# A change to a kernel

A Trainium2 kernel in raw Bass. Each change is traced through the code before it is run; then its result is given, and at the end why.

## The inputs

From the reference program:

~~~python
kernel_name = 'mk_decoder_preln_d1_seqx_r8_d90bc3'
~~~

The reference program's inputs, by name, type and shape:

~~~text
x: float32 [64, 64, 128]
ctx_1024: float32 [64, 64, 128]
L0_attn_W_DQ: float32 [128, 32]
L0_attn_b_DQ: float32 [32]
L0_attn_W_UQ: float32 [32, 1024]
L0_attn_b_UQ: float32 [1024]
L0_attn_W_DKV: float32 [128, 32]
L0_attn_b_DKV: float32 [32]
L0_attn_W_UK: float32 [32, 1024]
L0_attn_b_UK: float32 [1024]
L0_attn_W_UV: float32 [32, 1024]
L0_attn_b_UV: float32 [1024]
L0_attn_W_QR: float32 [32, 256]
L0_attn_b_QR: float32 [256]
L0_attn_W_KR: float32 [128, 32]
L0_attn_b_KR: float32 [32]
L0_attn_W_O: float32 [1024, 128]
L0_attn_b_O: float32 [128]
L0_xattn_Wg: float32 [128, 8]
L0_xattn_bg: float32 [8]
L0_xattn_W1: float32 [8, 128, 512]
L0_xattn_b1: float32 [8, 512]
L0_xattn_W2: float32 [8, 512, 128]
L0_xattn_b2: float32 [8, 128]
L0_ffn_gate_w: float32 [32, 128]
L0_ffn_gate_bias: float32 [32]
L0_ffn_w_gate: float32 [32, 64, 128]
L0_ffn_w_up: float32 [32, 64, 128]
L0_ffn_w_down: float32 [32, 128, 64]
L0_ffn_sh_gate: float32 [128, 128]
L0_ffn_sh_up: float32 [128, 128]
L0_ffn_sh_down: float32 [128, 128]
~~~

## The kernel

This version passes the check below. Parts that the changes do not touch are left out, as marked.

~~~python
import math
from contextlib import ExitStack
import concourse.bass as bass
from concourse import mybir
F32 = mybir.dt.float32
F32R = mybir.dt.float32r
U32 = mybir.dt.uint32
I32 = mybir.dt.int32
ALU = mybir.AluOpType
ACT = mybir.ActivationFunctionType
AX = mybir.AxisListType
ds = bass.ds
P = 128
T, D = 4096, 128
NT = T // P
ST = 512
NS = T // ST
TPS = ST // P
S = 64
SPT = P // S
H, DK, DC, DR = 8, 128, 32, 32
QR = DC + 1
KV = DC + DR
HP = H // 2
KR = S + QR
E1, F1 = 8, 512
FB = F1 // P
NC1 = E1 * FB
NBK = (2 * T + E1 * (ST - 1)) // ST
NCB = NBK * FB
E2, I2 = 32, 64
NP2 = E2 // 2
NC2 = NP2 + 1
GR, GE, TOPG = 8, 4, 4
NG = NC2 // 4 * 3 + 1
NP = 6
RAWS = 8
TURN = {28: (0,), 29: (1,), 30: (2,), 31: (3,), 32: (4,), 33: (5, 6), 34: (7, 8), 35: (9,), 36: (10,), 37: (11, 12)}
# ... lines 39 to 45 stand in the diff
HALVED = NBK - FULLS
HALF_TO = HALF_FROM + 2 * HALVED - 1
def width(b):
    return HALF if HALF_FROM <= b < HALF_TO and (b - HALF_FROM) % 2 == 0 else ST
SCALE2 = 2.5
EPS = 1e-5
HEAD = dict(xn=((-12, 0), (-11, 1), (-9, 2), (-9, 3)), xT=((-7, 0),), xh=((-6, 0),), xl=((-6, 0),), kv=((-5, 0),),
            cq=((-5, 0),), kvS=((-4, 0),), cqS=((-3, 0),), kvlo=((-4, 0),),
# ... lines 54 to 59 stand in the diff
NV = NT - 3
NQ = 4
CTX = dict(turn=(-6, -4, -3, -2), copy=(-4, -3, -2, -1), product=(-3, -2, -1, 0), read=(-2, -1, 0, 1), back=(1, 2))
PARTS = ((0, 4), (4, 8), (8, 16), (16, 32))
def head_steps(n, names):
    return [(name, (n - offset) // TPS, part) for name in names for offset, part in HEAD[name]
            if (n - offset) % TPS == 0 and 0 <= (n - offset) // TPS < NS]
SM_SCALE = 1.0 / math.sqrt(DK + DR)
HUGE = 1e30
LAG1, NB1, WB, XB, BB = 4, 6, 3, 3, 6
LAG2, RB2, CB2, TB2 = 5, 4, 11, 8
FAST, GROWN = 3, (8, 10)
SPLIT, HB2, HALVES = 2, 4, range(5, 17)
BEHIND, EARLY = 8, 5
SC = 4
BG = 2
NBG = NP2 // BG
SLOTS = dict(cmbA=-3, cmbB=-3, paggr=-2, prstd=-2, pnb=0, pxn=1, pxT_ps=3, pxT=3, fxl=4, lg=6, lgS=6, back=7, sc=8, rt_a=9,
             rt_b=10, rt_c=11, rt_d=12, c_ps=19, cT=19, accS=13, tp=14, x2=14)
FIRST = dict(cmbA=4, cmbB=4, paggr=4, pnb=5, pxn=6, pxT_ps=8, pxT=8, fxl=9, lg=10, lgS=10, back=11, sc=11, rt_a=12, rt_b=13,
             rt_c=14, rt_d=15, c_ps=19, cT=19)
def steps_at(i, p):
    steps = [(name, 1) for name, s in FIRST.items() if divmod(s, NC2) == (i, p)]
    return steps + [(name, j) for name, s in SLOTS.items() if name not in ("accS", "tp", "x2")
                    for j in [i + 1 - s // NC2] if s % NC2 == p and 2 <= j < NS]
def weighted_at():
    steps, done = {}, 0
    for n in range(NS * NC2):
        left = NS * NC2 - 1 - n
        last = max(1, done, n + 1 - min(BEHIND, left))
        steps[n], done = range(done, last), last
    assert done == NS * NC2
    return steps
def down_at():
    steps = {n: [] for n in range(NS * NC2 + LAG2)}
    for n, some in weighted_at().items():
        for m in some:
            steps[n + FAST + sum(m >= at for at in GROWN)].append(m)
    assert FAST + len(GROWN) == LAG2
    return steps
def halved_at():
    steps, k = {}, 0
    for n, some in weighted_at().items():
        here = [m for m in some if m % NC2 in HALVES and 1 <= m // NC2 < NS - 1]
        steps[n + SPLIT] = [(m, k + i) for i, m in enumerate(here)]
        k += len(here)
    return steps
class Chain:
    def __init__(self, eng, sem, per=0):
        self.eng, self.sem, self.per, self.base, self.k = eng, sem, per, 0, 0
    def round(self, j):
        self.base, self.k = j * self.per, 0
    def done(self, ins):
        self.k += 1
        ins.then_inc(self.sem, 1)
        self.eng.wait_ge(self.sem, self.base + self.k)
    def end(self):
        assert self.k == self.per, (self.k, self.per)
def decoder_kernel(nc, x, ctx_in, W_DQ, b_DQ, W_UQ, b_UQ, W_DKV, b_DKV, W_UK, b_UK, W_UV, b_UV, W_QR, b_QR,
                   W_KR, b_KR, W_O, b_O, Wg, bg, W1, b1, W2, b2, gate_w, gate_bias, w_gate, w_up, w_down,
                   sh_gate, sh_up, sh_down, out):
    def tiles(ap):
        return ap.rearrange("b s d -> (b s) d").rearrange("(t p) d -> p t d", p=P)
    def row(ap):
        return ap.rearrange("(o n) -> o n", o=1)
    def col(ap):
        return ap.rearrange("(n o) -> n o", o=1)
    x_v, out_v, ctx_v = tiles(x), tiles(out), tiles(ctx_in)
    xs = nc.dram_tensor("x_sorted", ((NBK + SPARE) * ST, D), F32, kind="Internal").ap()
    ys = nc.dram_tensor("y_sorted", ((NBK + SPARE) * ST, D), F32, kind="Internal").ap()
    cs = nc.dram_tensor("c_rows", (NS, E2, ST), F32, kind="Internal").ap()
    xs_v, ys_v = (z.rearrange("(b p t) d -> b p t d", p=P, t=TPS) for z in (xs, ys))
    with ExitStack() as stack:
        def allocator(st):
            return lambda name, shape, dt=F32: st.enter_context(nc.sbuf_tensor(name, shape, dt))
        sb = allocator(stack)
        bank = [stack.enter_context(nc.psum_tensor(f"bank{i}", [P, 512], F32)) for i in range(4)]
        score_banks = stack.enter_context(nc.psum_tensor("score_banks", [P, 2, 512], F32))
        bank += [score_banks[:, i, :] for i in range(2)]
        pair_banks = stack.enter_context(nc.psum_tensor("pair_banks", [P, 2, 512], F32))
# ... lines 140 to 145 left out
        before = sb("before", [P, GR, GR])
# ... lines 147 to 242 left out
        fxh, fxl = (a(n, [P, 2 * ST], F32R) for n in ("fxh", "fxl"))
        cT = a("cT", [P, P])
        lgS = a("lgS", [P, P])
# ... lines 246 to 317 left out
        F = {n: sem("f2_" + n) for n in (
            "up gate act rc t th tl dn accS tp x2 cmb1 cmb bst pstat prstd pnb pxn pxT_ps fxh xT fxl lg lgS back sc cw c_ps cT "
# ... lines 320 to 467 left out
        def _(pool):
# ... lines 469 to 480 left out
            ch.done(pool.memset(wdq_f[:, S + DC:KR], 0.0))
            biases = [(bkv[r * KV:r * KV + DC, :], col(b_DKV)) for r in range(2)]
            biases += [(bkv[r * KV + DC:(r + 1) * KV, :], col(b_KR)) for r in range(2)]
            biases += [(bq[r * S:r * S + DC, :], col(b_DQ)) for r in range(2)]
            for dst, src in biases:
                pool.dma_start(dst, src).then_inc(s_bias, 16)
            def rstd1(part):
                pool.wait_ge(s_stat, part + 1)
                t = slice(*PARTS[part])
                pool.tensor_tensor(mv1[:, t, 1], mv1[:, t, 1], mhalf[:, t], ALU.pow).then_inc(s_pow, 1)
            rstd1(0)
            rstd1(1)
            pool.wait_ge(s_split, 16 * 4)
            split(wdqh[:, :], wdql[:, :], wdq_f[:, :])
            split(wkvh[:, :], wkvl[:, :], wkv_f[:, :]).then_inc(s_gsplit, 1)
            pool.memset(ones_r[:, :], 1.0).then_inc(s_consts, 1)
            rstd1(2)
            pool.memset(meps[:, :], EPS)
            pool.memset(one[:, :], 1.0)
            pool.memset(vf[:, :, :, :, :], 0.0).then_inc(s_zeros, 1)
            pool.memset(wraw[:, WB - 1, 0, :], 0.0).then_inc(s_zeros, 1)
            pool.iota(rev[:, :], pattern=[[-1, E1]], base=E1, channel_multiplier=0,
                      allow_small_or_imprecise_dtypes=True).then_inc(s_consts, 1)
            ch.done(pool.memset(before[:, :, :], 1.0))
            pool.affine_select(out=before[:, :, :], in_=before[:, :, :], compare_op=ALU.is_gt, fill=0.0,
                               base=0, pattern=[[1, GR], [-1, GR]], channel_multiplier=0).then_inc(s_consts, 1)
            pool.iota(thr[:, :], pattern=[[ST, E1]], base=0, channel_multiplier=0,
                      allow_small_or_imprecise_dtypes=True).then_inc(s_consts, 1)
            pool.iota(blk[:, :], pattern=[[1, NBK + 1]], base=0, channel_multiplier=0,
                      allow_small_or_imprecise_dtypes=True)
            pool.iota(mine[:, :], pattern=[[1, 1]], base=0, channel_multiplier=1,
                      allow_small_or_imprecise_dtypes=True).then_inc(s_consts, 1)
            pool.memset(onesM[:, :], 1.0).then_inc(s_consts, 1)
            ch.done(pool.memset(tri[:, :], 1.0))
            pool.affine_select(out=tri[:, :], in_=tri[:, :], compare_op=ALU.is_gt, fill=0.0, base=0,
                               pattern=[[1, P]], channel_multiplier=-1).then_inc(s_consts, 1)
            def normalise_p(n):
                pool.wait_ge(A["rden"], n + 1)
                at = sm[:, n % NP, :].rearrange("p (h t) -> p h t", h=H)
                pool.tensor_tensor(at, at, rden[:, n % NP, :, :].to_broadcast([P, H, S]), ALU.mult)\
                    .then_inc(A["p"], 1)
            def rstd_pair(m):
                pool.wait_ge(A["eps"], m // 2 + 1)
                at = mva[:, (m - 1) % 8:(m - 1) % 8 + 2, 1]
                pool.tensor_tensor(at, at, mhalf[:, 0:2], ALU.pow).then_inc(A["rstd"], 1)
            def scatter(m):
                pool.wait_ge(A["xs"], m + 1)
                if m == 0:
                    pool.wait_ge(s_pos, 1)
                    pool.wait_ge(s_zero, 32)
                for c in range(2):
                    pool.indirect_dma_start(out=xs, out_offset=bass.IndirectOffsetOnAxis(ap=posi[:, m, c:c + 1], axis=0),
                                            in_=xsb[:, m % SC, :], in_offset=None).then_inc(s_sc[m % SC], 16)
            def router1_positions():
                pool.wait_ge(s_cnt, 1)
                pool.wait_ge(s_base, 1)
                ch.done(pool.tensor_tensor(pa[:, :, :], pa[:, :, :], nbase[:, :].unsqueeze(2).to_broadcast([P, E1, NT]),
                                           ALU.add))
                for c, chosen in enumerate((pick, pick2)):
                    ch.done(pool.tensor_tensor(chosen[:, :, :], pa[:, :, :].rearrange("p e t -> p t e"),
                                               chosen[:, :, :], ALU.mult))
                    ch.done(pool.tensor_tensor(fold[:, :, :], chosen[:, :, 0:4], chosen[:, :, 4:8], ALU.add))
                    ch.done(pool.tensor_tensor(fold[:, :, 0:2], fold[:, :, 0:2], fold[:, :, 2:4], ALU.add))
                    ch.done(pool.tensor_tensor(posf[:, :, c:c + 1], fold[:, :, 0:1], fold[:, :, 1:2], ALU.add))
                pool.tensor_copy(posi[:, :, :], posf[:, :, :]).then_inc(s_pos, 1)
            def add_out_bias(m):
                pool.wait_ge(A["xn"], m + 1)
                xr = x_all[:, m * TPS:(m + 1) * TPS, :]
                pool.tensor_tensor(xr, xr, obb[:, :].unsqueeze(1).to_broadcast([P, TPS, D]), ALU.add).then_inc(A["xo"], 1)
            rstd1(3)
            for n in range(NT + TAIL):
                m = n - LAG["norm"]
                if 0 <= m < NV:
                    normalise_p(m)
                if n == 4:
                    pool.wait_ge(s_N, 2)
                if 4 <= n < 4 + PB:
                    add_out_bias(n - 4)
                if n == 7:
                    router1_positions()
# ... lines 561 to 567 stand in the diff
                    scatter(e + 1)
            def w_high(b, part):
                if part == 0:
                    pool.wait_ge(s_w[b % WB], 48 * (b // WB + 1))
                if part == 0:
                    pool.wait_ge(B["up"], FB * (b - 1))
                if part == 1:
                    pool.wait_ge(B["dn"], FB * (b - 1))
                pool.tensor_scalar((W1h, W2h)[part][:, b % 2, :], wraw[:, b % WB, part, :], 1.0, 0.0, ALU.mult,
                                   ALU.add).then_inc(B[("w1h", "w2h")[part]], 1)
            def w2_low(b):
                pool.wait_ge(B["w2h"], b + 1)
                pool.tensor_tensor(W2l[:, b % 2, :], wraw[:, b % WB, 1, :], W2h[:, b % 2, :].bitcast(F32),
                                   ALU.subtract).then_inc(B["w2l"], 1)
            def w1_low(b):
                pool.wait_ge(B["w1h"], b + 1)
                pool.tensor_tensor(W1l[:, b % 2, :], wraw[:, b % WB, 0, :], W1h[:, b % 2, :].bitcast(F32),
                                   ALU.subtract).then_inc(B["w1l"], 1)
            def stored(count):
                pool.wait_ge(s_y[0], 16 * ((count + 1) // 2))
                pool.wait_ge(s_y[1], 16 * (count // 2))
            def gather(j, t):
                if t == 0 and j == 0:
                    stored(HALF_TO)
                if t == 0 and j == 2:
                    stored(NBK)
                if j >= 2 and t == 0:
                    pool.wait_ge(F["cmb"], TPS + 2 * (j - 2))
                for c in range(2):
                    pool.indirect_dma_start(
                        out=yg[:, j % 2, t, c, :], out_offset=None, in_=ys,
                        in_offset=bass.IndirectOffsetOnAxis(ap=posi[:, j * TPS + t, c:c + 1], axis=0))\
                        .then_inc(s_yg0[t] if j == 0 else s_yg[j % 2][t // 2], 16)
            def rstd(j):
                pool.wait_ge(F["pstat"], j + 1)
                pool.tensor_tensor(mvp[:, :, 1], mvp[:, :, 1], meps[:, :], ALU.add).then_inc(F["prstd"], 1)
                pool.wait_ge(F["prstd"], 2 * j + 1)
                pool.tensor_tensor(mvp[:, :, 1], mvp[:, :, 1], mhalf[:, 0:TPS], ALU.pow).then_inc(F["prstd"], 1)
            def combine(j, h):
                pool.wait_ge(s_yg[j % 2][h], 64 * ((j + 1) // 2))
                t = slice(j * TPS + 2 * h, j * TPS + 2 * h + 2)
                for c in range(2):
                    for u in (2 * h, 2 * h + 1):
                        ch.done(pool.tensor_scalar(yg[:, j % 2, u, c, :], yg[:, j % 2, u, c, :],
                                                   wts[:, j * TPS + u, c:c + 1], 0.0, ALU.mult, ALU.add))
                    ins = pool.tensor_tensor(x_all[:, t, :], x_all[:, t, :], yg[:, j % 2, 2 * h:2 * h + 2, c, :], ALU.add)
                    if c == 0:
                        ch.done(ins)
                ins.then_inc(F["cmb"], 1)
            for b in range(2, NBK):
                w_high(b, 0)
                w1_low(b)
                if 0 <= b - FIRST_AT["gather"] < 2:
                    gather(0, b - FIRST_AT["gather"])
                if b == FIRST_AT["gather"] + 2:
                    gather(0, 3)
                w_high(b, 1)
                w2_low(b)
                if b == FIRST_AT["gather"] + 1:
                    gather(0, 2)
                if b == FIRST_AT["rstd"]:
                    rstd(0)
            pool.wait_ge(s_eb, 2)
            first_stores = [pool.value_load(needed[0:1, k:k + 1], min_val=16 * (E1 // 2), max_val=16 * ((NBK + 1 - k) // 2))
                            for k in range(2)]
            for k in range(2):
                pool.wait_ge(s_y[k], first_stores[k])
                pool.tensor_tensor(turn[:, k:k + 1], mhalf[:, 0:1], mhalf[:, 0:1], ALU.mult)
            for t in range(TPS):
                gather(1, t)
            for h in range(2):
                combine(1, h)
            rstd(1)
            for i in range(NS):
                for p in range(NC2):
                    for name, j in steps_at(i, p):
                        if name == "prstd":
                            rstd(j)
                    if i + 2 < NS and p % 2 == 0 and p < 8:
                        gather(i + 2, p // 2)
# ... lines 648 to 650 left out
        def _(act):
# ... lines 652 to 805 left out
            def normalise(j):
                act.wait_ge(F["pnb"], j + 1)
                act.wait_ge(F["pxT_ps"], j)
# ... lines 809 to 812 left out
            def prep_x(j):
                act.wait_ge(F["pxT_ps"], j + 1)
                copy(fxh[:, (j % 2) * ST:(j % 2 + 1) * ST], prep_bank(j)[:, :]).then_inc(F["fxh"], 1)
                if j >= 1:
                    copy(xTt[:, :], bank[7][:, :]).then_inc(F["xT"], 1)
            def prep_lg(j):
                act.wait_ge(F["lg"], j + 1)
                copy(lgS[:, :], prep_bank(j)[:, 0:P]).then_inc(F["lgS"], 1)
            def prep_sc(j):
                act.wait_ge(F["back"], j + 1)
                act.activation(scores[:, :, :], prep_bank(j)[:, P:P + TPS * E2].rearrange("p (t e) -> p t e", t=TPS),
                               ACT.Sigmoid).then_inc(F["sc"], 1)
# ... lines 825 to 829 left out
            for n in range(NCB + LAG1):
# ... lines 831 to 835 left out
                for name, prep in (("pxT", prep_x), ("lgS", prep_lg), ("sc", prep_sc)):
                    if (b, c) == FIRST_AT[name]:
# ... lines 838 to 871 left out
            for i in range(NS):
                for p in range(NC2):
# ... lines 874 to 876 left out
                    for name, j in steps_at(i, p):
                        if name == "pxn":
                            normalise(j)
                        if name == "pxT":
                            prep_x(j)
                        if name == "lgS":
                            prep_lg(j)
                        if name == "sc":
# ... lines 885 to 893 left out
        def _(dve):
# ... lines 895 to 1080 left out
            def needed_ranks():
# ... lines 1082 to 1086 left out
            def needed_pieces():
# ... lines 1088 to 1092 left out
            def needed_slots():
# ... lines 1094 to 1275 left out
            def low_x(j):
                dve.wait_ge(F["fxh"], j + 1)
                dve.wait_ge(F["xT"], j + 1)
                at = slice((j % 2) * ST, (j % 2 + 1) * ST)
                tt(fxl[:, at], prep_bank(j)[:, :], fxh[:, at].bitcast(F32), ALU.subtract).then_inc(F["fxl"], 1)
# ... lines 1281 to 1283 left out
                tt(xr, xr, bank[7][:, :].rearrange("p (t d) -> p t d", t=TPS), ALU.add).then_inc(F["x2"], 1)
            def route_groups(j):
                dve.wait_ge(F["sc"], j + 1)
                pc.done(tt(sb_s[:, :, :], scores[:, :, :], gbias[:, :].unsqueeze(1).to_broadcast([P, TPS, E2]), ALU.add))
                v = sb_s[:, :, :].rearrange("p t (g e) -> p (t g) e", e=GE)
                tt(pairs[:, :, 0:3], v[:, :, 0:3], v[:, :, 1:4], ALU.add)
                tt(pairs[:, :, 3:5], v[:, :, 0:2], v[:, :, 2:4], ALU.add)
                pc.done(tt(pairs[:, :, 5:6], v[:, :, 0:1], v[:, :, 3:4], ALU.add))
                pc.done(dve.tensor_reduce(gsc[:, :, :].rearrange("p t g -> p (t g)"), pairs[:, :, :], AX.X, ALU.max))
            def route_rank(j):
                for t in range(TPS):
                    ins = dve.max(gtop[:, t, :], gsc[:, t, :])
                pc.done(ins)
                pc.done(dve.memset(gtop[:, :, TOPG:8], HUGE))
                apart(dve)
                for t in range(TPS):
                    ins = dve.match_replace(grep[:, t, :], gtop[:, t, :], gsc[:, t, :], -HUGE)
                pc.done(ins)
                pc.done(tt(grep[:, :, :], grep[:, :, :], gsc[:, :, :], ALU.not_equal))
                pc.done(tt(msk[:, :, :].rearrange("p t (g e) -> p (t g) e", e=GE),
                           sb_s[:, :, :].rearrange("p t (g e) -> p (t g) e", e=GE),
                           grep[:, :, :].rearrange("p t g -> p (t g)").unsqueeze(2).to_broadcast([P, TPS * GR, GE]),
                           ALU.mult))
            def route_experts(j):
                apart(dve)
                for t in range(TPS):
                    ins = dve.max(top8[:, t, :], msk[:, t, :])
                pc.done(ins)
                apart(dve)
                for t in range(TPS):
                    ins = dve.match_replace(rep[:, t, :], top8[:, t, :], msk[:, t, :], -HUGE)
                pc.done(ins)
            def route_weights(j):
                pc.done(tt(rep[:, :, :], rep[:, :, :], msk[:, :, :], ALU.not_equal))
                pc.done(tt(rep[:, :, :], rep[:, :, :], scores[:, :, :], ALU.mult))
                pc.done(dve.tensor_reduce(csum[:, :, :], rep[:, :, :], AX.X, ALU.add))
                pc.done(ts(csum[:, :, :], csum[:, :, :], 1e-20, None, ALU.add))
                pc.done(dve.reciprocal(csum[:, :, :], csum[:, :, :]))
                if j >= 1:
                    dve.wait_ge(F["c_ps"], j)
                dve.scalar_tensor_tensor(cw[:, :, :], rep[:, :, :], SCALE2,
                                         csum[:, :, :].to_broadcast([P, TPS, E2]), ALU.mult, ALU.mult)\
                    .then_inc(F["cw"], 1)
            prep = dict(cmbA=lambda j: row_statistics(j, 0), cmbB=lambda j: row_statistics(j, 1), paggr=aggregate, pnb=negated_mean,
                        fxl=low_x, rt_a=route_groups, rt_b=route_rank, rt_c=route_experts, rt_d=route_weights)
            def gated(n):
                dve.wait_ge(F["act"], n + 1)
                dve.wait_ge(F["up"], n + 1)
                if n >= CB2:
                    dve.wait_ge(F["t"], n - CB2 + 1)
                tt(rc_s[:, n % CB2, :], r_s[:, n % RB2, :], bank[3 + n % 3][:, :], ALU.mult).then_inc(F["rc"], 1)
            def weighted(n):
                i, p = n // NC2, n % NC2
                if n >= TB2:
                    dve.wait_ge(F["dn"], n - TB2 + 1)
                dve.wait_ge(F["rc"], n + 1)
                if p == 0:
                    dve.tensor_copy(t_s[:, n % TB2, :], rc_s[:, n % CB2, :]).then_inc(F["t"], 1)
                    return
                if (p - 1) % BG == 0:
                    g = (p - 1) // BG
                    dve.wait_ge(s_bc[g % 4], 32 * (i * NBG // 4 + g // 4 + 1))
                tt(t_s[:, n % TB2, :], rc_s[:, n % CB2, :], bcb[:, p - 1, :], ALU.mult).then_inc(F["t"], 1)
            def combine_first(t):
                dve.wait_ge(s_yg0[t], 32)
                for c in range(2):
                    if c == 1:
                        dve.wait_ge(F["cmb1"], t + 1)
                    xr = x_all[:, t, :]
                    dve.scalar_tensor_tensor(xr, yg[:, 0, t, c, :], wts[:, t, c:c + 1], xr, ALU.mult, ALU.add)\
                        .then_inc(F[("cmb1", "cmb")[c]], 1)
                dve.wait_ge(F["cmb"], t + 1)
                dve.bn_stats(st6p[:, t, :], x_all[:, t, :]).then_inc(F["bst"], 1)
                dve.wait_ge(F["bst"], t + 1)
                ins = dve.bn_aggr(mvp[:, t, :], st6p[:, t, :])
                if t == TPS - 1:
                    ins.then_inc(F["pstat"], 1)
            def normalise_first():
                negated_mean(0)
                for t in range(TPS):
# ... lines 1364 to 1386 stand in the diff
                    continue
                if c == 2 and b + 1 < NBK:
                    sorted_low(b + 1)
                dve.wait_ge(B["r"], n + 1)
                at = slice(0, width(b))
                tt(h1l[:, n % NB1, at], gate_bank1(n)[:, at], h1h[:, n % NB1, at].bitcast(F32), ALU.subtract)\
                    .then_inc(B["hl"], 1)
                first_supertile(b, c)
            route_rank(0)
            route_experts(0)
            gated(0)
            route_weights(0)
            for n in range(1, 3):
                gated(n)
            def low_t(m, k):
                dve.wait_ge(F["th"], k + 1)
                if k >= HB2:
                    dve.wait_ge(F["dn"], halves[k - HB2] + 1)
                tt(t_l[:, k % HB2, :], t_s[:, m % TB2, :], t_h[:, k % HB2, :].bitcast(F32), ALU.subtract)\
                    .then_inc(F["tl"], 1)
            steps, halved = weighted_at(), halved_at()
            halves = [m for some in halved.values() for m, _ in some]
            for i in range(NS):
                for p in range(NC2):
                    n = i * NC2 + p
                    here = [(name, j) for name, j in steps_at(i, p) if name in prep]
                    for name, j in here:
                        if i == 0 or not name.startswith("rt_"):
                            prep[name](j)
                    if n >= 3:
                        gated(n)
                    if n == 5:
                        dve.wait_ge(s_y[0], 16 * ((NBK + 1) // 2))
                        dve.wait_ge(s_y[1], 16 * (NBK // 2))
                    for m in steps[n]:
                        weighted(m)
                    for name, j in here:
                        if i >= 1 and name.startswith("rt_"):
                            prep[name](j)
                    for m, k in halved.get(n, ()):
                        low_t(m, k)
                    if i >= 1 and p == SLOTS["x2"]:
                        residual(i - 1)
            residual(NS - 1)
        @block.tensor
        def _(pe):
            mm = pe.matmul
            def transpose(dst, src):
                n = src.shape[0]
                return pe.transpose(dst, src, ident[0:n, 0:n])
            def unread(where, count):
                for _ in range(count):
                    mm(where[:, 0:P], ident[:, :], ident[:, :], start=True, stop=True)
            pe.wait_ge(s_ident, 1)
            unread(bank[6], 5)
            pe.wait_ge(s_heads, 16 * 6)
            for n, w in enumerate((wq_a, wk_a, wv_a)):
                for h in range(H):
                    ins = transpose(bank[3 + n][:, h * QR:(h + 1) * QR], w[:, h, :])
                ins.then_inc(s_hps, 1)
            unread(bank[6], 2)
            pe.wait_ge(s_hqk, 2)
            for h in range(H):
                for r in range(2):
                    mm(bank[3][r * S:r * S + DC, h * S:(h + 1) * S], hk[:, h, :], hq[:, h, :], start=True, stop=True)
            pe.wait_ge(s_rope, 16 * 2)
            for h in range(H):
                for r in range(2):
                    mm(bank[3][r * S + DC:(r + 1) * S, h * S:(h + 1) * S], wqr_a[:, h, :], ident[0:QR, 0:S],
                       start=True, stop=True)
            for h in range(H):
                j, k = h // HP, h % HP
                ins = mm(bank[4][j * S:(j + 1) * S, k:k + 1], hq[:, h, :], hkb[:, h, :], start=True, stop=True)
            ins.then_inc(s_gps, 1)
            unread(bank[6], 3)
            def spread_rows():
                pe.wait_ge(s_consts, 3)
                pe.wait_ge(s_small, N_SMALL)
                for at, r in ((64, gbrow), (48, brow)):
                    mm(bank[0][:, at:at + r.shape[1]], ones_r[:, :], r[:, :], start=True, stop=True)
# ... lines 1467 to 1635 left out
            def to_features(b):
# ... lines 1637 to 1641 left out
                if b == FIRST_AT["pxT_ps"][0] + 1:
# ... lines 1643 to 1646 left out
            for n in range(-LEAD, NT + TAIL):
# ... lines 1648 to 1664 left out
                if n in CTX["back"]:
                    logits_back(CTX["back"].index(n))
# ... lines 1667 to 1722 left out
            def up_product(i, p):
                n, w = i * NC2 + p, weights_of(p)
                at = slice((i % 2) * ST, (i % 2 + 1) * ST)
                xh_, xl_ = fxh[:, at], fxl[:, at]
# ... lines 1727 to 1738 left out
            def prep_x(j):
# ... lines 1740 to 1744 left out
                ins.then_inc(F["pxT_ps"], 1)
            def prep_logits(j):
# ... lines 1747 to 1751 left out
                ins.then_inc(F["lg"], 1)
            def prep_back(j):
                pe.wait_ge(F["lgS"], j + 1)
                transpose(prep_bank(j)[:, P:2 * P], lgS[:, :]).then_inc(F["back"], 1)
# ... lines 1756 to 1762 left out
            for n in range(NCB + LAG1):
# ... lines 1764 to 1772 left out
                for name, prep in (("pxT_ps", prep_x), ("lg", prep_logits), ("back", prep_back)):
                    if (b, c) == FIRST_AT[name]:
                        prep(0)
            def down_product(n):
                j, p = n // NC2, n % NC2
                pe.wait_ge(F["t"], n + 1)
                if n == 0:
                    pe.wait_ge(F["sc"], 1)
# ... lines 1781 to 1792 left out
            def to_tokens(j):
# ... lines 1794 to 1796 left out
                if j + 2 < NS:
                    pe.wait_ge(F["sc"], j + 3)
# ... lines 1799 to 1808 left out
            for i in range(NS):
                for p in range(NC2):
# ... lines 1811 to 1813 left out
                    for name, j in steps_at(i, p):
                        if name == "pxT_ps":
                            prep_x(j)
                        if name == "lg":
                            prep_logits(j)
                        if name == "back":
# ... lines 1820 to 1849 left out
~~~

## The check

Each version is built for the chip and then run in the instruction-level simulator with its race detector on. The run must end, and the outputs must be finite and agree with the reference within bounds. A version can fail by a data race, a semaphore race, a deadlock, NaN or inf, wrong values, a read of memory that it has not written, or a refusal by the build. The simulator fills memory that was never written with NaN and refuses most reads of bytes that still belong to an earlier tile.

## Change 1, to the kernel above

~~~diff
--- before.py
+++ after.py
@@ -39,7 +39,7 @@
 FB2 = (2, 3, 1, 2, 3, 1, 4, 5, 2, 4, 1, 2, 3)
 FIRST_W = {20: (0, 0), 21: (0, 1), 22: (1, 0), 23: (1, 1)}
 FIRST_AT = dict(gather=17, cmb=((18, 1), (18, 3), (19, 1), (19, 3)), rstd=20, pxn=(20, 1), pxT_ps=(21, 0), pxT=(21, 0),
-                lg=(22, 0), lgS=(22, 1), back=(22, 2), sc=(22, 3), rt_a=(23, 0))
+                lg=(22, 0), lgS=(22, 1), back=(22, 2), sc=(23, 0), rt_a=(23, 0))
 HALF = ST // 2
 FULLS, HALF_FROM = 16, 2
 SPARE = FULLS // 2
@@ -54,6 +54,7 @@
             keys=((-3, 0), (-3, 1), (-2, 2), (-2, 3)), kst=((-2, 0), (-2, 1), (-1, 2), (-1, 3)), v=((0, 0),), vh=((1, 0),))
 LAG = dict(exp=1, sum=2, norm=3, pT=4, u=5, out=6, rstd=7, xs=8, scatter=9)
 LATE = NT - 8
+SINGLE = LATE - 2
 LEAD = 12
 TAIL = 10
 PB = 4
@@ -561,7 +562,9 @@
                 o, e = n - LAG["rstd"], n - LAG["scatter"]
                 if 0 <= o < LATE and o % 2 == 1:
                     rstd_pair(o)
-                if 0 <= e < NT and e % 2 == 0:
+                if 0 <= e < SINGLE:
+                    scatter(e)
+                if SINGLE <= e < NT and e % 2 == 0:
                     scatter(e)
                     if LATE <= e + 3 < NT:
                         rstd_pair(e + 3)
@@ -1364,23 +1367,23 @@
                     ins = ts(xnp[:, t, :], x_all[:, t, :], mvp[:, t, 0:1], mvp[:, t, 1:2], ALU.subtract, ALU.mult)
                 ins.then_inc(F["pxn"], 1)
             def features_first():
-                dve.wait_ge(F["pxT_ps"], 1)
+                dve.wait_ge(F["fxh"], 1)
                 dve.tensor_copy(xTt[:, :], prep_bank(0)[:, :]).then_inc(F["xT"], 1)
             def first_supertile(b, c):
                 if (b, c) in FIRST_AT["cmb"]:
                     combine_first(FIRST_AT["cmb"].index((b, c)))
-                for at, piece in (((15, 1), needed_ranks), ((16, 1), needed_pieces), ((17, 1), needed_slots)):
+                for at, piece in (((9, 1), needed_ranks), ((11, 1), needed_pieces), ((13, 1), needed_slots)):
                     if (b, c) == at:
                         piece()
                 if (b, c) == FIRST_AT["pxn"]:
                     normalise_first()
-                if (b, c) == FIRST_AT["pxT"]:
-                    features_first()
-                    low_x(0)
             for n in range(NCB + LAG1 + 1):
                 b, c = n // FB, n % FB
                 if c == 0 and 0 <= b - 2 < NBK:
                     y_out(b - 2)
+                if (b, c) == FIRST_AT["pxT"]:
+                    features_first()
+                    low_x(0)
                 if (b, c) == FIRST_AT["rt_a"]:
                     route_groups(0)
                 if n >= NCB:
~~~

### Trace

1. The hunks in order.
 - `FIRST_AT["sc"]` goes from (22, 3) to (23, 0). This moves the first Sigmoid, which reads `prep_bank(0)`, writes `scores` and increments `F["sc"]`.
 - `SINGLE = LATE - 2` is new.
 - The pool loop issues scatters one per trip while e < SINGLE, then in pairs. It touches `xsb`, `posi`, `xs` and `s_sc`.
 - `features_first` waits on `F["fxh"]` instead of `F["pxT_ps"]`.
 - The three `needed_*` pieces move to (9,1), (11,1), (13,1).
 - `features_first` and `low_x(0)` move to the head of the DVE trip.

2. Constants: NT = 32, LATE = 24, SINGLE = 22. NBK = (8192 + 8*511)//512 = 23 and NCB = 92.

3. Are all scatters issued once? With e = n - 9: n = 9 gives scatter(0), n = 10 gives scatter(1), and n = 30 gives scatter(21). At n = 31, e = 22 is even and issues 22 and 23; e = 24, 26, 28 and 30 follow, the last at n = 39. The loop runs to n = 41. That makes 32 tiles in unchanged order, so each `s_sc[m % SC]` receives the same increments in the same order.

4. Does any `rstd_pair` get lost? The old nested call was live only when e + 3 >= 24, so for even e from 22. It still runs for e = 22, 24, 26, 28, giving 25, 27, 29, 31. The first branch covers odd o up to 23. All 16 pairs remain.

5. Can the later odd scatter deadlock? scatter(m), m odd, now follows `normalise_p(m+6)` and `rstd_pair(m+2)` on Pool. It used to follow `normalise_p(m+5)` and `rstd_pair(m)`. The writer of `xsb` slot m % 4 needs scatter(m) only for tile m + 4, at lag 8, about trip m + 12. `rden` for m + 6 is due by about trip m + 9, when the writer is at tile m + 1 and needs scatter(m-3), issued at Pool trip m + 6. For m = 21: `normalise_p(27)` and `rstd_pair(23)` precede it, and tile 25 is about three trips away. No cycle appears. The producer's own wait is left out. `s_pos` and `s_zero` are still waited at m = 0, which goes first on the same queue.

6. Does `features_first` still see the transposed bank? ACT's `prep_x(0)` does `act.wait_ge(F["pxT_ps"], j + 1)` before the copy that increments `F["fxh"]`. So fxh >= 1 implies the PE writes landed. It also puts DVE's read of `prep_bank(0)` after ACT's read; the Trainium skill's PSUM page counts a simultaneous read by two engines as a collision. For j = 0 ACT makes no `xT` copy, so DVE's increment is the first one, and `low_x(0)` waits both. This closes on the ACT wait.

7. Can the earlier position at (21,0), n = 84, block? DVE then waits on ACT trip 84, which waits on PE `prep_x(0)`, which needs `pxn` from DVE (20,1), n = 81. DVE has issued `hl` to n = 83 and `sorted_low(21)` at n = 82. PE's down products lag by LAG1 = 4, so they need `hl` near 80. Nothing printed needs DVE's `hl` for n = 84 before `pxT_ps`. The block stands before the `n >= NCB` test, but 84 < 92, so it runs once.

8. Does moving `needed_*` read too early? Their order is kept and all lie after DVE's attention loop. Pool reads `needed` after `s_eb` >= 2, only after its b loop, so earlier writing is harmless there. Their bodies are left out, so scratch that is busy at b = 9 to 13 cannot be excluded or shown. `Chain` counts as the code is traced, so a moved `done` keeps its numbers consistent.

9. Is `prep_sc(0)` reached at (23,0)? That is n = 92; ACT's `for n in range(NCB + LAG1)` reaches 95. The test stands at trip level, but lines 831 to 835 are left out; a `continue` for n >= NCB there would leave `F["sc"]` at zero. No printed line shows one. `back` is issued at PE n = 90, so the Sigmoid's input is ready.

10. Who depends on the later Sigmoid? DVE `route_groups(0)` at n = 92 waits `F["sc"]` >= 1, before its `n >= NCB` branch. PE `down_product(0)` waits the same value at n == 0. At ACT n = 92 earlier chunks need DVE results only up to n = 91, which DVE issued before blocking. The wait is later by one trip and closes no visible cycle. `scores` is next written for j = 1 in the second loop, after `back` 2.

11. Weighing: no fault is found in printed lines. The riskiest new access is DVE's read of `prep_bank(0)` at the head of trip 84, closed by `dve.wait_ge(F["fxh"], 1)` together with ACT's `pxT_ps` wait. What remains is the unseen ACT guard at n = 92, a possible hang, and the unseen `needed_*` scratch. The forecast is a pass.

Verdict before the run: it passes the check (chance of passing: 82 in 100).

### Result

The version passed the check. It also gave the right result on a Trainium2 chip.

## Why change 1 passed

A near version failed with a data race:

~~~text
PsumBankConflict: PSUM bank conflict (core 0): Activation READ(pair_banks) and the earlier DVE READ(pair_banks) both use PSUM bank 6, partitions 0-31, and nothing orders them: the earlier instruction is DVE instruction #641 and engine Activation is only synchronized with DVE instructions through #637.
Prior Instruction I-6108 : DVE TensorCopy wait:S[f2_pxT_ps]>=1 out=[dt.float32@xTt_set:[[512, 128], [1, 512]]] in=[dt.float32@pair_banks_set:[[1024, 128], [1, 512]]]  update:S[f2_xT]++1
[cut]
~~~

From that version to this one:

~~~diff
--- before.py
+++ after.py
@@ -1368,5 +1368,5 @@
                 ins.then_inc(F["pxn"], 1)
             def features_first():
-                dve.wait_ge(F["pxT_ps"], 1)
+                dve.wait_ge(F["fxh"], 1)
                 dve.tensor_copy(xTt[:, :], prep_bank(0)[:, :]).then_inc(F["xT"], 1)
             def first_supertile(b, c):
~~~

The easiest place to break is the DVE read of `prep_bank(0)` in `features_first`, now called at the head of DVE trip (21, 0). ACT's `prep_x(0)` reads the same bank into `fxh`, and both reads are released by the same PE increment of `pxT_ps`. Waiting on `pxT_ps` orders each read after PE but not against the other. The PSUM skill page gives the deciding rule: two different engines on one bank and quadrant at once collide, reads against reads included.

`dve.wait_ge(F["fxh"], 1)` closes this. ACT attaches that increment to its copy out of the bank, after `act.wait_ge(F["pxT_ps"], j + 1)`, so the DVE read follows both PE's write and ACT's read. `low_x(0)` then waits for `fxh` too.

The near version differs only in that wait. Its message names the DVE TensorCopy into `xTt` with `wait:S[f2_pxT_ps]>=1` and an Activation read of `pair_banks`, both in bank 6. That Activation read is likely the copy to `fxh`.

The kernel before the change also waited only on `pxT_ps`. There `first_supertile` ran after `dve.wait_ge(B["r"], n + 1)` in the same trip, which likely ordered DVE after ACT's copy; the increment of `B["r"]` is left out. Moving the call to the head of the trip lost that wait.

The trace in hindsight. The forecast was right. Step 6 decided it: it saw two engines reading `prep_bank(0)` and closed the pair with the `fxh` increment on ACT's copy. It did not name the `B["r"]` wait that the move removes from in front of the read. Steps 5, 7, 8, 9 and 10 rested partly on left-out lines: the `xsb` writer, PE's order, the `needed_*` bodies and ACT's trip head. The simulator result settles for this build that n = 92 reaches the Sigmoid and that neither the moved pieces nor the single scatters race or hang. The chip run separately shows a right result.

To carry over. When a PSUM read is moved ahead of another wait in its trip, check whether that wait was what ordered it against another engine's read of the same bank. A shared wait on the producer does not order the two readers.
